# A change to a kernel

A Trainium2 kernel in raw Bass. Each change is traced through the code before it is run; then its result is given, and at the end why.

## The inputs

From the reference program:

~~~python
kernel_name = 'mk_conv_attn_hybrid_d2_conv_nchw128_r2_0b04b8'
~~~

The reference program's inputs, by name, type and shape:

~~~text
x: float32 [8, 64, 32, 32]
L0_conv_W_in: float32 [64, 256]
L0_conv_conv_w: float32 [128, 2]
L0_conv_conv_b: float32 [128]
L0_conv_W_x: float32 [128, 36]
L0_conv_W_dt: float32 [4, 128]
L0_conv_b_dt: float32 [128]
L0_conv_A_log: float32 [128, 16]
L0_conv_D: float32 [128]
L0_conv_W_out: float32 [128, 64]
L0_conv_gn_gamma: float32 [64]
L0_conv_gn_beta: float32 [64]
L1_attn_w_attn: float32 [64, 192]
L1_attn_w_proj: float32 [64, 64]
L1_ffn_router_w: float32 [64, 8]
L1_ffn_router_b: float32 [8]
L1_ffn_expert_w: float32 [8, 64, 64]
L1_ffn_expert_b: float32 [8, 64]
~~~

## The kernel

This version passes the check below. Parts that the changes do not touch are left out, as marked.

~~~python
import struct
from contextlib import ExitStack
import concourse.bass as bass
from concourse import mybir
F32 = mybir.dt.float32
BF16 = mybir.dt.bfloat16
ALU = mybir.AluOpType
ACT = mybir.ActivationFunctionType
AX = mybir.AxisListType
P = 128
BANK = 512
MASKED = -1e30
# ... lines 13 to 15 left out
class Batch:
    def __init__(self, register, offset):
# ... lines 18 to 20 left out
        self.is_first = register is None and offset == 0
class Signal:
    def __init__(self, ctx, nc, name, per, base=0):
        self.sem = ctx.enter_context(nc.semaphore(name))
# ... lines 25 to 27 left out
        constant = self.base + batch.offset * self.per + count
        return constant if batch.register is None else batch.register * self.per + constant
def mamba_attention_moe(nc, x, W_in, conv_w, conv_b, W_x, W_dt, b_dt, A_log, D, W_out, gn_gamma, gn_beta,
                        w_attn, w_proj, router_w, router_b, expert_w, expert_b, out):
    B, C, HH, WW = x.shape
    T = HH * WW
# ... lines 34 to 36 left out
    E = router_w.shape[1]
# ... lines 38 to 41 left out
    TB = T // P
# ... lines 43 to 50 left out
    K1 = C + 32
# ... lines 52 to 58 left out
    t1_dram = nc.dram_tensor("t1_dram", (B, P, TB * C), F32, kind="Internal").ap()
    zeros_dram = nc.dram_tensor("zeros_dram", (3, 4, T), BF16, kind="Internal").ap()
    max_parts_dram = nc.dram_tensor("max_parts_dram", (3 * H, T), BF16, kind="Internal").ap()
    with ExitStack() as ctx:
        def sb(name, shape, dt=F32):
            return ctx.enter_context(nc.sbuf_tensor(name, shape, dt))
        ps = ctx.enter_context(nc.psum_tensor("ps", [P, 8, BANK], F32))
        def banks(n, k=1):
            return ps[:, n:n + k, :].rearrange("p a b -> p (a b)")
        w_conv = sb("w_conv", [P, DI])
        w_z = sb("w_z", [P, DI])
        conv_rows = sb("conv_rows", [P, 2 * DI])
        conv_bias = sb("conv_bias", [P, 1])
        w_x = sb("w_x", [P, R + 2 * NS])
        w_x_dt_t = sb("w_x_dt_t", [R, P])
        w_dt = sb("w_dt", [R, DI])
        w_dt_full = sb("w_dt_full", [P, DI])
        dt_bias = sb("dt_bias", [P, 1])
        w_bc = sb("w_bc", [P, 2, NS, CH])
        a_scale = sb("a_scale", [P, NJ])
        d_skip = sb("d_skip", [P, 1])
        w_out = sb("w_out", [P, C])
        gn_gamma_half = sb("gn_gamma_half", [C, 1])
        gn_beta_half = sb("gn_beta_half", [C, 1])
        group_mean = sb("group_mean", [C, G, CG])
        w_qk = sb("w_qk", [K1, 2 * C])
        w_v = sb("w_v", [K1, C])
        w_o = sb("w_o", [C, C])
        w_router = sb("w_router", [K1, E])
        w_expert = sb("w_expert", [K1, E, C])
        ident = sb("ident", [P, P])
        ident_bf = sb("ident_bf", [P, P], BF16)
        mask_q = sb("mask_q", [P, P], BF16)
        mask_k = sb("mask_k", [P, P], BF16)
        pick = sb("pick", [P, JG, NS, CH], BF16)
        fold = sb("fold", [P, JG, GW])
        state_sum = sb("state_sum", [P, CH])
        minus_half = sb("minus_half", [P, TB])
        expert_start = sb("expert_start", [P, TB, E])
        xs = sb("xs", [P, T])
        xc = sb("xc", [P, T])
        z_gate = sb("z_gate", [P, T])
        b_rep = sb("b_rep", [P, T])
        c_rep = sb("c_rep", [P, T])
        dt_rows = sb("dt_rows", [P, NG, T], BF16)
        u_rows = sb("u_rows", [P, NG, T], BF16)
        decay = sb("decay", [P, 2, T])
        drive = sb("drive", [P, 3, T])
        state = sb("state", [P, 2, T])
        read = sb("read", [P, 2 * NG, T])
        rest = decay
        z_tanh = decay[:, 0, :]
        relu = drive[:, 0, :]
        silu_h, silu_t = drive[:, 1, :], drive[:, 2, :]
        softplus_a, softplus_b = state[:, 0, :], state[:, 1, :]
        y_skip, y = state[:, 0, :], state[:, 1, :]
        dt, u = read[:, 0, :], read[:, 1, :]
        x1, rest_qk = read[0:C, 2, :], read[:, 2, :]
        gn_h, gn_t = read[0:C, 3, :], read[0:C, 7, :]
        qk_part = [read[:, *place].bitcast(BF16) for place in ((3, slice(0, T // 2)), (3, slice(T // 2, T)),
                                                               (7, slice(0, T // 2)))]
        part = [read[:, 4 + i // 2, (i % 2) * (T // 2):(i % 2 + 1) * (T // 2)].bitcast(BF16) for i in range(6)]
        gn_stats = sb("gn_stats", [C, 2, 6])
        gn_mv = sb("gn_mv", [C, 2])
        gn_group = sb("gn_group", [C, 2])
        gn_v = sb("gn_v", [C, 5])
        residual = sb("residual", [C, T])
        t1 = sb("t1", [P, TB, C])
        t1_back = sb("t1_back", [P, TB, C])
        t2 = sb("t2", [P, TB, C])
        xcen = sb("xcen", [P, 2, TB, C])
        xn = sb("xn", [P, 2, TB, C])
        ln_s = sb("ln_s", [P, 2, 5, TB])
        xn_t = sb("xn_t", [K1, 2, T])
        v_aug = sb("v_aug", [P, TB, H, GW])
        q_stack = sb("q_stack", [P, H, T], BF16)
        k_stack = sb("k_stack", [P, H, T], BF16)
        row_max = sb("row_max", [P, TB, H])
        max_rest = sb("max_rest", [P, TB, H])
        max_parts = sb("max_parts", [P, TB, 3, H], BF16)
        max_t = sb("max_t", [3 * H, T], BF16)
        probs = sb("probs", [P, 2 * QUAD, BANK])
        acc_sb = sb("acc_sb", [P, 2, BANK])
        den = sb("den", [P, TB, H])
        attn = sb("attn", [P, TB, C])
        attn_t = xn_t[0:C, 1, :]
        moe_out = sb("moe_out", [P, TB, C])
        gate_m = sb("gate_m", [P, 4, TB])
        gate_e = sb("gate_e", [P, 10, TB, E])
        moe = sb("moe", [P, 2, E, C])
        x_out = moe[0:C, :, :, :].rearrange("p a e c -> p (a e c)")
        w_qk_by_head = z_gate[0:C, 0:2 * C]
        a_log, a_exp = z_gate[:, 2 * C:2 * C + NS], z_gate[:, 3 * C:3 * C + NS]
        chunk_of = z_gate[:, 4 * C:4 * C + NJ]
        a_spread = z_gate[:, T // 2:T // 2 + P].rearrange("p (n e) -> p n e", e=CH)
        weights_in = ctx.enter_context(nc.semaphore("weights_in"))
        masks_built = ctx.enter_context(nc.semaphore("masks_built"))
        dve_setup = ctx.enter_context(nc.semaphore("dve_setup"))
        pe_setup = ctx.enter_context(nc.semaphore("pe_setup"))
        act_setup = ctx.enter_context(nc.semaphore("act_setup"))
        pool_chain = ctx.enter_context(nc.semaphore("pool_chain"))
        zeros_set = ctx.enter_context(nc.semaphore("zeros_set"))
        zeros_out = ctx.enter_context(nc.semaphore("zeros_out"))
        LOADS, LATE_LOADS = 16, 7
        late_weights_in = ctx.enter_context(nc.semaphore("late_weights_in"))
        a_spread_ready = ctx.enter_context(nc.semaphore("a_spread_ready"))
        setup_dmas = [0]
        with nc.Block() as block:
            @block.sync
            def _(sp):
                sp.wait_ge(dve_setup, 5)
                def load(dst, src, strided=False):
                    sp.dma_start(dst, src, allow_slow_non_contiguous=strided).then_inc(weights_in, 16)
                    setup_dmas[0] += 1
                load(xs[0:C, :], xr[0, :, :])
                load(xs[C:2 * C, 1:T], xr[0, :, 0:T - 1])
                load(w_conv[0:C, :], W_in[:, 0:DI])
                load(w_conv[C:2 * C, :], W_in[:, 0:DI])
                load(w_z[0:C, :], W_in[:, DI:2 * DI])
                load(conv_rows[:, :], conv_w.rearrange("(a d) k -> a (d k)", a=1).to_broadcast([P, 2 * DI]))
                load(conv_bias[:, :], conv_b.rearrange("(d a) -> d a", a=1))
                load(w_x[:, :], W_x[:, :])
                load(w_x_dt_t[:, :], W_x[:, 0:R].rearrange("d r -> r d"), strided=True)
                load(w_dt[:, :], W_dt[:, :])
                load(dt_bias[:, :], b_dt.rearrange("(d a) -> d a", a=1))
                load(a_log, A_log[:, :])
                load(d_skip[:, :], D.rearrange("(d a) -> d a", a=1))
                load(gn_gamma_half[:, :], gn_gamma.rearrange("(d a) -> d a", a=1))
                load(gn_beta_half[:, :], gn_beta.rearrange("(d a) -> d a", a=1))
                load(w_qk_by_head, w_attn[:, 0:2 * C])
                assert setup_dmas[0] == LOADS
            @block.vector
            def _(dve):
                dve.memset(w_z[C:P, :], 0.0).then_inc(dve_setup, 1)
                dve.memset(w_qk[C:K1, :], 0.0).then_inc(dve_setup, 1)
                dve.memset(w_v[C:K1, :], 0.0).then_inc(dve_setup, 1)
                dve.memset(w_router[C:K1, :], 0.0).then_inc(dve_setup, 1)
                dve.memset(w_expert[C:K1, :, :], 0.0).then_inc(dve_setup, 1)
                dve.memset(xn_t[C:K1, :, :], 1.0).then_inc(dve_setup, 1)
                dve.memset(xs[C:2 * C, 0:1], 0.0).then_inc(dve_setup, 1)
                dve.memset(v_aug[:, :, :, DH:GW], 1.0).then_inc(dve_setup, 1)
                dve.memset(k_stack[64:P, :, :].bitcast(F32), TWO_BF16_ONES).then_inc(dve_setup, 1)
                dve.memset(minus_half[:, :], -0.5).then_inc(dve_setup, 1)
                dve.memset(expert_start[:, :, :], 1.0).then_inc(dve_setup, 1)
                dve.wait_ge(dve_setup, 11)
                dve.memset(expert_start[:, :, 0:1], 0.0).then_inc(dve_setup, 1)
                dve.wait_ge(weights_in, 16 * LOADS)
                conv_k = conv_rows[:, :].rearrange("p (d k) -> p k d", k=2)
                for rows, tap in ((slice(0, C), 1), (slice(C, 2 * C), 0)):
                    dve.scalar_tensor_tensor(w_conv[rows, :], w_conv[rows, :], 0.5, conv_k[rows, tap, :],
                                             ALU.mult, ALU.mult).then_inc(dve_setup, 1)
                for t in (w_z[0:C, :], conv_bias[:, :], gn_gamma_half[:, :], gn_beta_half[:, :]):
                    dve.tensor_scalar(t, t, 0.5, None, ALU.mult).then_inc(dve_setup, 1)
                dve.tensor_copy(w_qk[0:C, :].rearrange("p (s d h) -> p s d h", s=2, d=DH),
                                w_qk_by_head.rearrange("p (s h d) -> p s d h", s=2, d=DH)).then_inc(dve_setup, 1)
                for k in range(2):
                    cols = w_x[:, R + k * NS:R + (k + 1) * NS]
                    dve.tensor_copy(w_bc[:, k, :, :], cols.unsqueeze(2).to_broadcast([P, NS, CH]))\
                       .then_inc(dve_setup, 1)
                dve.wait_ge(pe_setup, 1)
                dve.tensor_copy(w_dt_full[:, :], ps[:, 0, 0:DI]).then_inc(dve_setup, 1)
                dve.wait_ge(masks_built, 1)
                dve.wait_ge(act_setup, 1)
                dve.tensor_tensor(a_spread, a_exp.unsqueeze(2).to_broadcast([P, NS, CH]),
                                  state_sum[:, :].unsqueeze(1).to_broadcast([P, NS, CH]), ALU.mult)\
                   .then_inc(a_spread_ready, 1)
                dve.wait_ge(pe_setup, 2)
                dve.tensor_scalar(a_scale[:, :], ps[:, 1, 0:NJ], -1.0, None, ALU.mult).then_inc(dve_setup, 1)
                for q in range(JG):
                    dve.tensor_copy(fold[:, q, q * CH:(q + 1) * CH], state_sum[:, :]).then_inc(dve_setup, 1)
# ... lines 229 to 233 left out
            def _(pe):
                pe.wait_ge(weights_in, 16 * LOADS)
                pe.matmul(ps[:, 0, 0:DI], w_x_dt_t[:, :], w_dt[:, :], start=True, stop=True).then_inc(pe_setup, 1)
                pe.wait_ge(a_spread_ready, 1)
                pe.matmul(ps[:, 1, 0:NJ], a_spread.rearrange("p n e -> p (n e)"), chunk_of, start=True, stop=True)\
                  .then_inc(pe_setup, 1)
            @block.gpsimd
            def _(pool):
# ... lines 242 to 246 left out
                def diagonal(tile, pattern, base, fill=1.0, op=ALU.not_equal, mult=1):
                    then(pool.affine_select(out=tile, in_=tile, pattern=pattern, compare_op=op, fill=fill,
                                            base=base, channel_multiplier=mult))
# ... lines 250 to 271 left out
        def signal(name, per, base=0):
            return Signal(ctx, nc, name, per, base)
        EARLY_STEPS = [(0, 0, 4), (1, 0, 2), (1, 2, 2)]
        SCORE_STEPS = EARLY_STEPS + [(i, h, 2 if i < QB else 1) for quad in range(H // QUAD) for i in range(TB)
# ... lines 276 to 330 left out
        expert_ps = signal("expert_ps", TB)
# ... lines 332 to 375 left out
        weighted = signal("weighted", TB)
        combined = signal("combined", TB)
# ... lines 378 to 388 left out
        held = {name: ctx.enter_context(nc.semaphore(f"held_{name}")) for name in ("pe", "dve", "sp")}
        def hold(engine, name):
            engine.sem_inc(held[name])
# ... lines 392 to 434 left out
        def add_softplus(engine, c):
            engine.wait_ge(softplus_steps.sem, softplus_steps.at(c, 3))
            engine.wait_ge(relued.sem, relued.at(c, 1))
            engine.tensor_tensor(dt, relu, softplus_a, ALU.add).then_inc(dt_ready.sem, 1)
        def make_u(engine, c):
            engine.wait_ge(dt_ready.sem, dt_ready.at(c, 1))
            engine.tensor_tensor(u, dt, xc[:, :], ALU.mult).then_inc(u_ready.sem, 1)
# ... lines 442 to 449 left out
        def scale(engine, n, batch):
            engine.tensor_tensor(xn[:, n, :, :], xcen[:, n, :, :],
                                 ln_s[:, n, 4, :].unsqueeze(2).to_broadcast([P, TB, C]), ALU.mult)\
                  .then_inc(xn_ready[n].sem, 1)
        with nc.Block() as block:
            @block.sync
            def _(sp):
                def program(a, c, p, b, f):
                    if p:
                        if not p.is_first:
                            sp.wait_ge(x1_ready.sem, x1_ready.at(p, 0))
                            hold(sp, "sp")
                        sp.dma_start(residual[:, :], xr[p.number, :, :]).then_inc(residual_in.sem, 16)
                    if a:
                        if c:
                            sp.wait_ge(z_ps.sem, z_ps.at(c, NH))
                            hold(sp, "sp")
                        if not a.is_first:
                            sp.dma_start(xs[0:C, :], xr[a.number, :, :]).then_inc(x_in.sem, 16)
                            sp.dma_start(xs[C:2 * C, 1:T], xr[a.number, :, 0:T - 1]).then_inc(x_in.sem, 16)
                    if f:
                        sp.wait_ge(t1_stored.sem, t1_stored.at(f, 16))
                        hold(sp, "sp")
                        sp.dma_start(t1_back[:, :, :].rearrange("p i c -> p (i c)"), t1_dram[f.number, :, :])\
                          .then_inc(t1_back_in.sem, 16)
                    if c:
                        for r, parts in enumerate((high_parts, mid_parts, low_parts)):
                            for n, (rows, arrived) in enumerate(((dt_rows, dt_rows_in), (u_rows, u_rows_in))):
                                sp.wait_ge(parts.sem, parts.at(c, n + 1))
                                hold(sp, "sp")
                                for g in range(NG):
                                    sp.dma_start(rows[32 * r:32 * (r + 1), g, :],
                                                 part[3 * n + r][GW * g:GW * (g + 1), :]).then_inc(arrived.sem, 16)
                    if p:
                        sp.wait_ge(t1_copied.sem, t1_copied.at(p, 1))
                        hold(sp, "sp")
                        sp.dma_start(t1_dram[p.number, :, :], t1[:, :, :].rearrange("p i c -> p (i c)"))\
                          .then_inc(t1_stored.sem, 16)
                        if not p.is_first:
                            for quad in range(2):
                                sp.wait_ge(stacks_in[quad].sem, stacks_in[quad].at(p, 0))
                                hold(sp, "sp")
                        for r, parts in enumerate((qk_high, qk_mid, qk_low)):
                            sp.wait_ge(parts.sem, parts.at(p, 1))
                            hold(sp, "sp")
# ... lines 495 to 498 left out
                    if b:
                        sp.wait_ge(max_t_copied.sem, max_t_copied.at(b, 1))
                        hold(sp, "sp")
                        sp.dma_start(max_parts_dram[:, :], max_t[:, :]).then_inc(max_t_out.sem, 16)
                        sp.wait_ge(max_t_out.sem, max_t_out.at(b, 16))
                        hold(sp, "sp")
                        sp.dma_start(q_stack[KQ - 3:KQ, :, :],
                                     max_parts_dram.rearrange("(r h) t -> r h t", h=H)).then_inc(max_in.sem, 16)
                    if p:
                        sp.wait_ge(qk_parts_out.sem, qk_parts_out.at(p, 16 * 8))
                        hold(sp, "sp")
                        for quad in range(2):
                            if b:
                                last_step = LAST_STEP[NH * quad + NH - 1]
                                sp.wait_ge(weights_ps.sem, weights_ps.at(b, QUAD * (last_step + 1)))
                                hold(sp, "sp")
                            heads = slice(quad * QUAD, (quad + 1) * QUAD)
                            sp.wait_ge(zeros_out, 16)
                            sp.dma_start(q_stack[KQ - 3:KQ, heads, :], zeros_dram[:, :, :])\
                              .then_inc(stacks_in[quad].sem, 16)
                            for shift in range(3):
                                rows = slice(3 * DH * shift, 3 * DH * (shift + 1))
                                for stack, src in ((q_stack, q_parts_dram[0:3, :, :]),
                                                   (k_stack, k_parts_dram[shift:shift + 3, :, :])):
                                    sp.dma_start(stack[rows, heads, :],
                                                 src.rearrange("a (d h) t -> (a d) h t", h=H)[:, heads, :])\
                                      .then_inc(stacks_in[quad].sem, 16)
                    if f:
                        sp.wait_ge(x_out_copied.sem, x_out_copied.at(f, NH))
                        hold(sp, "sp")
                        sp.dma_start(outr[f.number, :, :], x_out).then_inc(out_stored.sem, 16)
                def load_late(dst, src):
                    sp.dma_start(dst, src).then_inc(late_weights_in, 16)
                load_late(w_out[:, :], W_out[:, :])
                load_late(w_v[0:C, :], w_attn[:, 2 * C:3 * C])
                load_late(w_o[:, :], w_proj[:, :])
                load_late(w_router[0:C, :], router_w[:, :])
                load_late(w_router[C:C + 1, :], router_b.rearrange("(a e) -> a e", a=1))
                load_late(w_expert[0:C, :, :], expert_w.rearrange("e d c -> d e c"))
                load_late(w_expert[C:C + 1, :, :], expert_b.rearrange("(a e) c -> a e c", a=1))
                sp.wait_ge(zeros_set, 1)
                sp.dma_start(zeros_dram[:, :, :], q_stack[64:67, 0:QUAD, :]).then_inc(zeros_out, 16)
                pipeline(sp, program)
                sp.wait_ge(out_stored.sem, out_stored.at(Batch(None, B), 0))
            @block.gpsimd
            def _(pool):
                pool.sem_inc(out_stored.sem, out_stored.base)
                def inverse_root(n, batch):
                    pool.wait_ge(ln_var[n].sem, ln_var[n].at(batch, 1))
                    pool.tensor_tensor(ln_s[:, n, 4, :], ln_s[:, n, 3, :], minus_half[:, :], ALU.pow)\
                        .then_inc(ln_rstd[n].sem, 1)
                def program(_, c, p, b, f):
                    def gate_y():
                        pool.wait_ge(skipped.sem, skipped.at(p, 1))
                        pool.tensor_tensor(y, y_skip, z_gate[:, :], ALU.mult).then_inc(y_ready.sem, 1)
                    def group_inverse_root():
                        pool.wait_ge(gn_chain.sem, gn_chain.at(p, 7))
                        pool.tensor_tensor(gn_v[:, 1:2], gn_v[:, 0:1], minus_half[0:C, 0:1], ALU.pow)\
                            .then_inc(gn_rstd.sem, 1)
                    def add_residual():
                        pool.wait_ge(gn_gated.sem, gn_gated.at(p, 1))
                        pool.wait_ge(residual_in.sem, residual_in.at(p, 16))
                        pool.tensor_tensor(x1, x1, residual[:, :], ALU.add).then_inc(x1_ready.sem, 1)
# ... lines 562 to 568 left out
                    for batch, work in ((p, gate_y), (p, group_inverse_root),
                                        (c and b, lambda: add_softplus(pool, c)), (c and b, lambda: make_u(pool, c)),
                                        (p, add_residual), (c and b, lambda: less_high(pool, c, 0)),
                                        (c and b, lambda: less_high(pool, c, 1)), (p, normalise_first),
                                        (c and b, lambda: less_mid(pool, c, 0)),
                                        (c and b, lambda: less_mid(pool, c, 1)), (p, qk_less_mid)):
                        if batch:
                            work()
                    if c:
                        pool.wait_ge(c_copied.sem, c_copied.at(c, 1))
                        if p:
                            pool.wait_ge(qk_parts_out.sem, qk_parts_out.at(p, 16 * 8))
                    for k in range(NJ):
                        if c:
                            pool.wait_ge(scanned.sem, scanned.at(c, NH * (k + 1)))
                            if k >= 2 * NG:
                                pool.wait_ge(folded.sem, folded.at(c, NH * (k // NG - 1)))
                            pool.tensor_tensor(read[:, k % (2 * NG), :], state[:, k % 2, :], c_rep[:, :], ALU.mult)\
                                .then_inc(read_out.sem, 1)
                        if f and k == 1:
                            inverse_root(1, f)
                pipeline(pool, program)
            @block.scalar
            def _(act):
                def program(_, c, p, b, f):
                    def silu_argument():
                        act.wait_ge(conv_ps.sem, conv_ps.at(c, NH))
                        if p:
                            act.wait_ge(scanned.sem, scanned.at(c, 0))
                        act.activation(silu_h, banks(0, 2), ACT.Identity, bias=conv_bias[:, :])\
                           .then_inc(silu_parts.sem, 1)
                        act.activation(silu_t, banks(0, 2), ACT.Tanh, bias=conv_bias[:, :])\
                           .then_inc(silu_parts.sem, 1)
                    def gate_tanh():
                        act.wait_ge(z_ps.sem, z_ps.at(c, NH))
                        act.activation(z_tanh, banks(front_bank("z", b), 2), ACT.Tanh).then_inc(z_tanh_done.sem, 1)
                    def group_norm():
                        act.wait_ge(gn_bias.sem, gn_bias.at(p, 1))
                        act.activation(gn_h, banks(2, 2)[0:C, :], ACT.Identity, bias=gn_v[:, 4:5],
                                       scale=gn_v[:, 2:3]).then_inc(gn_parts.sem, 1)
                        act.activation(gn_t, banks(2, 2)[0:C, :], ACT.Tanh, bias=gn_v[:, 4:5],
                                       scale=gn_v[:, 2:3]).then_inc(gn_parts.sem, 1)
# ... lines 611 to 623 left out
                    def take_t1():
                        square(0, p)
                        if not p.is_first:
# ... lines 627 to 659 left out
                    def bank_of(user):
                        return banks(RING[places[user] % len(RING)])
                    def decay_unit(k2):
# ... lines 663 to 667 left out
                        act.activation(decay[:, k % 2, halves(h)], bank_of(("dt", k2)), ACT.Exp,
                                       scale=a_scale[:, j:j + 1])\
                           .then_inc(decayed.sem, 1)
                    def take_turn(turn):
                        kind, n = turn
                        from_bank = bank_of(turn)[0:C, :]
# ... lines 674 to 685 left out
                        elif kind == "out_t":
                            act.wait_ge(x_out_ps.sem, x_out_ps.at(f, n + 1))
                            act.copy(x_out[:, halves(n)], from_bank).then_inc(x_out_copied.sem, 1)
# ... lines 689 to 693 left out
                    def softmax_step(s, heads):
                        n, quad, half, j = KEY_STEPS[s]
                        w = BANK - max(0, j * P - half * BANK)
                        for hq in heads:
# ... lines 698 to 701 left out
                            act.activation(probs[:, e % (2 * QUAD), 0:w], bank_of(("scores", e))[:, 0:w],
# ... lines 703 to 705 left out
                    for s, units, turns in ROUNDS:
# ... lines 707 to 717 left out
                        if f:
                            for turn in turns:
                                take_turn(turn)
# ... lines 721 to 724 left out
            def _(dve):
                def program(_, c, p, b, f):
                    def gate_scan():
                        dve.wait_ge(folded.sem, folded.at(p, NH * JG))
                        dve.scalar_tensor_tensor(y_skip, xc[:, :], d_skip[:, :], banks(2, 2), ALU.mult, ALU.add)\
                           .then_inc(skipped.sem, 1)
                    def take_values():
                        if not b.is_first:
# ... lines 733 to 736 left out
                    def channel_statistics():
                        dve.wait_ge(out_ps.sem, out_ps.at(p, NH))
                        for h in range(NH):
                            dve.bn_stats(gn_stats[:, h, :], ps[0:C, 2 + h, :]).then_inc(gn_chain.sem, 1)
                        dve.wait_ge(gn_chain.sem, gn_chain.at(p, 2))
                        hold(dve, "dve")
                        dve.bn_aggr(gn_mv[:, :], gn_stats[:, :, :]).then_inc(gn_chain.sem, 1)
                        dve.wait_ge(gn_chain.sem, gn_chain.at(p, 3))
                        dve.scalar_tensor_tensor(gn_mv[:, 1:2], gn_mv[:, 0:1], gn_mv[:, 0:1], gn_mv[:, 1:2],
                                                 ALU.mult, ALU.add).then_inc(gn_chain.sem, 1)
                    mean, mean_sq = gn_group[:, 0:1], gn_group[:, 1:2]
                    def group_variance():
                        dve.wait_ge(gn_ps.sem, gn_ps.at(p, 1))
                        dve.tensor_copy(gn_group[:, :], ps[C:2 * C, 2, 0:2]).then_inc(gn_chain.sem, 1)
                        dve.wait_ge(gn_chain.sem, gn_chain.at(p, 5))
                        dve.scalar_tensor_tensor(gn_v[:, 3:4], mean, mean, mean_sq, ALU.mult, ALU.subtract)\
                           .then_inc(gn_chain.sem, 1)
                        dve.wait_ge(gn_chain.sem, gn_chain.at(p, 6))
                        dve.tensor_scalar(gn_v[:, 0:1], gn_v[:, 3:4], -1.0, GN_EPS, ALU.mult, ALU.add)\
                           .then_inc(gn_chain.sem, 1)
                    def group_scale():
                        dve.wait_ge(gn_rstd.sem, gn_rstd.at(p, 1))
                        dve.tensor_tensor(gn_v[:, 2:3], gn_v[:, 1:2], gn_gamma_half[:, :], ALU.mult)\
                           .then_inc(gn_chain.sem, 1)
                        dve.wait_ge(gn_chain.sem, gn_chain.at(p, 8))
                        dve.scalar_tensor_tensor(gn_v[:, 3:4], mean, gn_v[:, 2:3], gn_beta_half[:, :],
                                                 ALU.mult, ALU.subtract).then_inc(gn_chain.sem, 1)
                        dve.wait_ge(gn_chain.sem, gn_chain.at(p, 9))
                        dve.tensor_scalar(gn_v[:, 4:5], gn_v[:, 3:4], -1.0, None, ALU.mult)\
                           .then_inc(gn_bias.sem, 1)
                    def gate_group_norm():
                        dve.wait_ge(gn_parts.sem, gn_parts.at(p, 2))
                        dve.scalar_tensor_tensor(x1, gn_t, 1.0, gn_h, ALU.add, ALU.mult).then_inc(gn_gated.sem, 1)
                    def convolved():
# ... lines 771 to 773 left out
                        dve.scalar_tensor_tensor(xc[:, :], silu_t, 1.0, silu_h, ALU.add, ALU.mult)\
                           .then_inc(xc_ready.sem, 1)
                    def centre(n, batch, src):
                        dve.tensor_reduce(ln_s[:, n, 0, :], src, AX.X, ALU.add).then_inc(ln_chain[n].sem, 1)
                        dve.wait_ge(ln_chain[n].sem, ln_chain[n].at(batch, 1))
                        dve.tensor_scalar(ln_s[:, n, 1, :], ln_s[:, n, 0, :], 1.0 / C, None, ALU.mult)\
                           .then_inc(ln_chain[n].sem, 1)
                        dve.wait_ge(ln_chain[n].sem, ln_chain[n].at(batch, 2))
                        dve.tensor_tensor(xcen[:, n, :, :], src,
                                          ln_s[:, n, 1, :].unsqueeze(2).to_broadcast([P, TB, C]), ALU.subtract)\
                           .then_inc(centred[n].sem, 1)
                    def variance(n, batch):
                        dve.wait_ge(squared[n].sem, squared[n].at(batch, 1))
                        dve.tensor_reduce(ln_s[:, n, 2, :], xn[:, n, :, :], AX.X, ALU.add)\
                           .then_inc(ln_chain[n].sem, 1)
                        dve.wait_ge(ln_chain[n].sem, ln_chain[n].at(batch, 3))
                        dve.tensor_scalar(ln_s[:, n, 3, :], ln_s[:, n, 2, :], 1.0 / C, LN_EPS, ALU.mult, ALU.add)\
# ... lines 791 to 797 left out
                    def gated():
# ... lines 799 to 801 left out
                        dve.scalar_tensor_tensor(z_gate[:, :], z_tanh, 1.0, banks(front_bank("z", b), 2), ALU.add, ALU.mult)\
                           .then_inc(z_ready.sem, 1)
                    def row_maxima(s):
# ... lines 805 to 807 left out
                        dve.tensor_reduce(row_max[:, i, h0:h0 + nh], scores[:, :, 0:P * (i + 1)], AX.X, ALU.max,
# ... lines 809 to 836 left out
                    def bank_of(user):
                        return banks(RING[places[user] % len(RING)])
                    def early_maxima(n):
                        i, h0, nh = SCORE_STEPS[n]
                        dve.wait_ge(scores_ps.sem, scores_ps.at(p, n + 1))
                        scores = bank_of(("early", n))[:, 0:nh * P * (i + 1)].rearrange("p (h k) -> p h k", h=nh)
                        dve.tensor_reduce(row_max[:, i, h0:h0 + nh], scores, AX.X, ALU.max,
# ... lines 844 to 848 left out
                    def scan_half(k2):
# ... lines 850 to 856 left out
                        dve.tensor_tensor_scan(state[:, k % 2, halves(h)], decay[:, k % 2, halves(h)],
                                               bank_of(("u", k2)), state[:, k % 2, BANK - 1:BANK] if h else 0.0,
                                               ALU.mult, ALU.add).then_inc(scanned.sem, 1)
                    def drive_in_bank(k2):
                        dve.wait_ge(u_rep.sem, u_rep.at(c, k2 + 1))
                        dve.tensor_tensor(bank_of(("u", k2)), bank_of(("u", k2)), b_rep[:, halves(k2 % 2)],
                                          ALU.mult).then_inc(driven.sem, 1)
                    def scan(k):
# ... lines 865 to 868 left out
                        dve.tensor_tensor_scan(state[:, k % 2, :], decay[:, k % 2, :], drive[:, k % 3, :], 0.0,
                                               ALU.mult, ALU.add).then_inc(scanned.sem, NH)
                    def drive_unit(k2):
# ... lines 872 to 875 left out
                        dve.tensor_tensor(drive[:, k % 3, halves(h)], bank_of(("u", k2)), b_rep[:, halves(h)],
                                          ALU.mult)\
# ... lines 878 to 880 left out
                    def divide_heads(n):
# ... lines 882 to 885 left out
                        heads = bank_of(("heads", n)).rearrange("p (i h d) -> p i h d", i=QB, d=GW)
# ... lines 887 to 890 left out
                        dve.tensor_tensor(out_heads, heads[:, :, :, 0:DH],
                                          den[:, blocks, hs].unsqueeze(3).to_broadcast([P, QB, QUAD, DH]),
                                          ALU.mult).then_inc(attn_ready.sem, 1)
                    (shifted, ex, is_1, count_1, first, left, is_2, count_2, both, gate) = (
# ... lines 895 to 903 left out
                    def per_expert(t):
                        return t.unsqueeze(2).to_broadcast([P, TB, E])
                    def gates():
                        dve.wait_ge(gate_exped.sem, gate_exped.at(f, 1))
                        then(dve.tensor_reduce(top_1, ex, AX.X, ALU.max))
                        then(dve.tensor_tensor(is_1, ex, per_expert(top_1), ALU.is_ge))
                        then(dve.tensor_tensor_scan(flat(count_1), flat(expert_start[:, :, :]), flat(is_1), 0.0,
                                                    ALU.mult, ALU.add))
                        then(dve.scalar_tensor_tensor(first, count_1, 1.0, is_1, ALU.is_equal, ALU.mult))
                        then(dve.scalar_tensor_tensor(left, first, -2.0, ex, ALU.mult, ALU.add))
                        then(dve.tensor_reduce(top_2, left, AX.X, ALU.max))
                        then(dve.tensor_tensor(is_2, left, per_expert(top_2), ALU.is_ge))
                        then(dve.tensor_tensor_scan(flat(count_2), flat(expert_start[:, :, :]), flat(is_2), 0.0,
                                                    ALU.mult, ALU.add))
                        then(dve.scalar_tensor_tensor(both, count_2, 1.0, is_2, ALU.is_equal, ALU.mult))
                        then(dve.tensor_tensor(both, both, first, ALU.add))
                        then(dve.tensor_tensor(top, top_1, top_2, ALU.add))
                        then(dve.reciprocal(inverse, top))
                        then(dve.tensor_tensor(both, both, ex, ALU.mult))
                        then(dve.tensor_tensor(gate, both, per_expert(inverse), ALU.mult))
                    def take_turn(turn):
                        kind, n = turn
                        if kind == "proj":
                            dve.wait_ge(proj_ps.sem, proj_ps.at(f, 1))
                            dve.wait_ge(t1_back_in.sem, t1_back_in.at(f, 16))
                            attended = bank_of(turn).rearrange("p (i c) -> p i c", c=C)
                            dve.tensor_tensor(t2[:, :, :], t1_back[:, :, :], attended, ALU.add)\
                               .then_inc(t2_ready.sem, 1)
                            dve.wait_ge(t2_ready.sem, t2_ready.at(f, 1))
                            centre(1, f, t2[:, :, :])
                        elif kind == "router":
                            dve.wait_ge(router_ps.sem, router_ps.at(f, 1))
                            logits = bank_of(turn)[:, 0:TB * E].rearrange("p (i e) -> p i e", e=E)
                            then(dve.tensor_reduce(top, logits, AX.X, ALU.max))
                            dve.tensor_tensor(shifted, logits, per_expert(top), ALU.subtract)\
                               .then_inc(gate_centred.sem, 1)
                        elif kind == "expert":
                            dve.wait_ge(expert_ps.sem, expert_ps.at(f, n + 1))
                            if n >= 2:
                                dve.wait_ge(combined.sem, combined.at(f, n - 1))
                            else:
                                dve.wait_ge(out_stored.sem, out_stored.at(f, 0))
                            dve.tensor_tensor(moe[:, n % 2, :, :], bank_of(turn).rearrange("p (e c) -> p e c", c=C),
                                              gate[:, n, :].unsqueeze(2).to_broadcast([P, E, C]), ALU.mult)\
                               .then_inc(weighted.sem, 1)
                            dve.wait_ge(weighted.sem, weighted.at(f, n + 1))
                            dve.tensor_reduce(moe_out[:, n, :], moe[:, n % 2, :, :].rearrange("p e c -> p c e"),
                                              AX.X, ALU.add).then_inc(combined.sem, 1)
                            if n == TB - 1:
                                dve.wait_ge(combined.sem, combined.at(f, TB))
                                dve.tensor_tensor(moe_out[:, :, :], moe_out[:, :, :], t2[:, :, :], ALU.add)\
                                   .then_inc(x2_ready.sem, 1)
                    def scale_second():
                        dve.wait_ge(ln_rstd[1].sem, ln_rstd[1].at(f, 1))
                        scale(dve, 1, f)
                    between = ((VARIANCE_AT, lambda: variance(1, f)), (SCALE_AT, scale_second), (GATES_AT, gates))
                    if c:
                        dve.wait_ge(b_copied.sem, b_copied.at(c, 1))
                    for n, (s, units, turns) in enumerate(ROUNDS):
                        if c:
                            for k2 in units:
                                if b:
                                    drive_unit(k2)
                                else:
                                    drive_in_bank(k2)
                                    scan_half(k2)
                        if b and n == 0:
                            take_max_t()
                        if f:
                            for turn in turns:
                                take_turn(turn)
# ... lines 975 to 991 left out
            def _(pe):
# ... lines 993 to 997 left out
                def program(_, c, p, b, f):
                    def project(weights, src, bank, h, rows=P):
                        return pe.matmul(ps[0:rows, bank + h, :], weights, src[:, halves(h)], start=True, stop=True)
# ... lines 1001 to 1004 left out
                    def by_tokens(src, weights, dst, width):
                        for i in range(TB):
# ... lines 1007 to 1009 left out
                    def fold_round(batch, q, h):
                        pe.wait_ge(read_out.sem, read_out.at(batch, NG * (q + 1)))
                        for g in range(NG):
                            k = NG * q + g
                            last = pe.matmul(ps[GW * g:GW * (g + 1), 2 + h, :], fold[:, q, :],
# ... lines 1015 to 1023 left out
                    def out_projection(h):
                        if p.is_first and h == 0:
                            pe.wait_ge(late_weights_in, 16 * LATE_LOADS)
                        pe.wait_ge(y_ready.sem, y_ready.at(p, 1))
                        project(w_out[:, :], y, 2, h, C).then_inc(out_ps.sem, 1)
                    def group_mean_product(_):
                        pe.wait_ge(gn_chain.sem, gn_chain.at(p, 4))
                        hold(pe, "pe")
                        pe.matmul(ps[C:2 * C, 2, 0:2], group_mean[:, :, :].rearrange("p g c -> p (g c)"), gn_mv[:, :],
                                  start=True, stop=True).then_inc(gn_ps.sem, 1)
                    def x1_to_tokens(_):
                        pe.wait_ge(x1_ready.sem, x1_ready.at(p, 1))
                        hold(pe, "pe")
                        for i in range(TB):
                            last = pe.transpose(banks(2)[:, i * C:(i + 1) * C], x1[:, tokens(i)], ident[0:C, 0:C])
                        last.then_inc(t1_ps.sem, 1)
                    def xn_to_channels(h):
                        pe.wait_ge(t1_copied.sem, t1_copied.at(p, 1))
                        pe.wait_ge(xn_ready[0].sem, xn_ready[0].at(p, 1))
                        hold(pe, "pe")
# ... lines 1044 to 1048 left out
                    def convolution(h):
                        if not c.is_first:
# ... lines 1051 to 1076 left out
                    def score_step(s):
# ... lines 1078 to 1080 left out
                        for hh in range(nh):
                            for h in range(i // QB + 1):
# ... lines 1083 to 1086 left out
                                last = pe.matmul(ps[:, bank, 0:w], q_stack[:, h0 + hh, tokens(i)],
                                                 k_stack[:, h0 + hh, h * BANK:h * BANK + w],
                                                 start=True, stop=not diagonal)
                                if diagonal:
                                    last = pe.matmul(ps[:, bank, w - P:w], ident_bf[:, :], mask_q[:, :],
# ... lines 1092 to 1098 left out
                    for s in range(NSCORE):
# ... lines 1100 to 1103 left out
                        if b and s >= NEARLY:
                            if s == SECOND_QUAD:
                                pe.wait_ge(stacks_in[1].sem, stacks_in[1].at(b, 16 * 7))
                            if s == NEARLY and not b.is_first:
# ... lines 1108 to 1120 left out
                    def turn_maxima():
                        pe.wait_ge(max_parts_ready.sem, max_parts_ready.at(b, 1))
                        for i in range(TB):
# ... lines 1124 to 1142 left out
                    def unit(k2):
                        if k2 == 0:
                            if c.is_first:
# ... lines 1146 to 1152 left out
                    def take_turn(turn):
                        kind, n = turn
                        half_blocks = range(n * QB, (n + 1) * QB)
                        bank = free_bank(turn)
                        if turn == users[0]:
                            if not b:
                                pe.wait_ge(x_out_copied.sem, x_out_copied.at(f, 0))
                        if kind == "attn_t":
                            pe.wait_ge(attn_ready.sem, attn_ready.at(f, len(GROUPS)))
                            hold(pe, "pe")
                            to_channels(attn, half_blocks, bank).then_inc(attn_t_ps.sem, 1)
                        elif kind == "proj":
                            pe.wait_ge(attn_t_copied.sem, attn_t_copied.at(f, NH))
                            by_tokens(attn_t, w_o[:, :], bank, C).then_inc(proj_ps.sem, 1)
                        elif kind == "xn_t":
                            pe.wait_ge(xn_ready[1].sem, xn_ready[1].at(f, 1))
                            hold(pe, "pe")
                            to_channels(xn[:, 1, :, :], half_blocks, bank).then_inc(xnt_ps[1].sem, 1)
                        elif kind == "router":
                            pe.wait_ge(xnt_copied[1].sem, xnt_copied[1].at(f, NH))
                            by_tokens(xn_t[:, 1, :], w_router[:, :], bank, E).then_inc(router_ps.sem, 1)
                        elif kind == "expert":
                            pe.matmul(bank, xn_t[:, 1, tokens(n)],
                                      w_expert[:, :, :].rearrange("p e c -> p (e c)"), start=True, stop=True)\
                              .then_inc(expert_ps.sem, 1)
                        else:
                            pe.wait_ge(x2_ready.sem, x2_ready.at(f, 1))
                            hold(pe, "pe")
                            to_channels(moe_out, half_blocks, bank).then_inc(x_out_ps.sem, 1)
                    def weigh(s, heads):
                        n, quad, half, j = KEY_STEPS[s]
                        lo = max(half * BANK, j * P)
                        w = (half + 1) * BANK - lo
                        diagonal = lo == j * P
                        for hq in heads:
                            head, bank = quad * QUAD + hq, free_bank(("scores", QUAD * s + hq))
                            last = pe.matmul(bank[:, 0:w], k_stack[:, head, tokens(j)],
                                             q_stack[:, head, lo:lo + w], start=True, stop=not diagonal)
                            if diagonal:
                                last = pe.matmul(bank[:, 0:P], ident_bf[:, :], mask_k[:, :],
                                                 start=False, stop=True)
                            last.then_inc(weights_ps.sem, 1)
                    def add_values(s):
                        n, quad, half, j = KEY_STEPS[s]
# ... lines 1197 to 1200 left out
                        for hq in range(QUAD):
                            last = pe.matmul(ps[GW * hq:GW * (hq + 1), ACC, lo:BANK],
# ... lines 1203 to 1215 left out
                    for n, (s, units, turns) in enumerate(ROUNDS):
# ... lines 1217 to 1239 left out
                        if f:
                            for turn in turns:
                                take_turn(turn)
# ... lines 1243 to 1270 left out
~~~

## The check

Each version is built for the chip and then run in the instruction-level simulator with its race detector on. The run must end, and the outputs must be finite and agree with the reference within bounds. A version can fail by a data race, a semaphore race, a deadlock, NaN or inf, wrong values, a read of memory that it has not written, or a refusal by the build. The simulator fills memory that was never written with NaN and refuses most reads of bytes that still belong to an earlier tile. The race detector takes semaphore waits and drains, with what follows from them, as order. Queue order serves between TensorE's matmuls and transposes, except in the row-tile case below; on another engine it does not order a compute instruction's write after an earlier compute instruction's read, whatever the distance. It also counts as data races, when nothing orders them, two engines on one PSUM bank and 32-partition quadrant, reads included; two matmuls from different row tiles of one tiling mode into one bank and quadrant; and two Pool instructions in which different Q7 cores both read or both write the same 16 partitions, the cores being counted from each operand's start partition. A wait on an engine's compute instruction covers its earlier compute instructions. Most reads of SBUF or PSUM bytes last written under another tensor's name are refused, padding included.

## Change 1, to the kernel above

~~~diff
--- before.py
+++ after.py
@@ -199,6 +199,7 @@
                 dve.memset(v_aug[:, :, :, DH:GW], 1.0).then_inc(dve_setup, 1)
                 dve.memset(k_stack[64:P, :, :].bitcast(F32), TWO_BF16_ONES).then_inc(dve_setup, 1)
                 dve.memset(minus_half[:, :], -0.5).then_inc(dve_setup, 1)
+                dve.tensor_tensor_reduce(minus_half[:, :], ps[:, 3, 0:TB], minus_half[:, :], 1.0, -1e30, ALU.add, ALU.max, ln_s[:, 0, 0, 0:1]).then_inc(dve_setup, 1)
                 dve.memset(expert_start[:, :, :], 1.0).then_inc(dve_setup, 1)
                 dve.wait_ge(dve_setup, 11)
                 dve.memset(expert_start[:, :, 0:1], 0.0).then_inc(dve_setup, 1)
~~~

### Trace

1. One hunk, one added line in the vector setup block, between the memset of `minus_half` and the memset of `expert_start`. It adds a `tensor_tensor_reduce` with output `minus_half[:, :]`, inputs `ps[:, 3, 0:TB]` (PSUM bank 3) and `minus_half[:, :]`, constants 1.0 and -1e30, ops add and max, an accumulator output `ln_s[:, 0, 0, 0:1]`, and one more `dve_setup` increment. No wait is added.

2. Operands. `minus_half` is [P, TB] F32 and `ps[:, 3, 0:TB]` is [P, TB] F32, so the shapes agree. `ln_s` is [P, 2, 5, TB], so the accumulator slice is [P, 1]. Does the engine accept the mix? The Trainium skill's PSUM page allows VectorE at most one tensor input from PSUM, and only one is there; both outputs are 4-byte SBUF. All operands start at partition 0. Whether the builder takes these positional arguments in this order is not shown by any printed line. No refusal follows from the operand rules.

3. Neighbours on the same engine. The line before is `dve.memset(minus_half[:, :], -0.5).then_inc(dve_setup, 1)`. By count it is increment 10: `w_z` 1, `w_qk` 2, `w_v` 3, `w_router` 4, `w_expert` 5, `xn_t` 6, `xs` 7, `v_aug` 8, `k_stack` 9, `minus_half` 10. The new instruction reads and rewrites the same bytes as increment 11. Does anything order that read after the memset's write? No `wait_ge` or drain stands between them; the first DVE wait in the block, `dve.wait_ge(dve_setup, 11)`, comes two instructions later. The Trainium skill's VectorE page says that the per-op pipeline drain does not make a same-engine read-after-write safe and that a semaphore removes the hazard. The check takes only waits and explicit drains as order on this engine. So the read and the second write of `minus_half` are unordered with the memset, on every schedule.

4. The wait value. Before the change, `expert_start`'s memset was increment 11, and `dve.wait_ge(dve_setup, 11)` placed it before `dve.memset(expert_start[:, :, 0:1], 0.0)`. Now the reduce is 11 and the memset is 12. Does the wait still cover that memset? Value 11 is reached when the reduce finishes, with the memset of `expert_start` possibly in flight. The second memset writes column 0 of the same bytes. That is a second unordered pair, write against write.

5. The other early waiter. `sp.wait_ge(dve_setup, 5)` is met by the fifth memset, ahead of the addition, so its meaning does not move. The remaining increments come from the same engine; further waits on `dve_setup` may be in lines 229 to 233, which are left out. The printed code shows no deadlock, because every threshold is still reached with one extra increment available.

6. Who writes `ps` bank 3 before this read? In the setup block PE writes `ps[:, 0, 0:DI]` and `ps[:, 1, 0:NJ]`, banks 0 and 1, both after `weights_in` or `a_spread_ready`. Bank 3 is filled only in the second block, for example by `fold_round` at `2 + h` with h = 1. So the read takes unwritten PSUM, NaN in the simulator. No bank conflict arises with the PE setup products, since their banks differ.

7. Would the values survive? The sum is written over `minus_half`, which Pool uses as the exponent in `ALU.pow` for `inverse_root` and `group_inverse_root`. NaN there would reach every normalisation if the simulator let the read through. Even with zeros in bank 3 the exponent would stay -0.5, so the damage rests on the contents of bank 3.

8. The accumulator write. `ln_s[:, 0, 0, 0:1]` is rewritten by `centre(0, ...)` in the next block before it is read, so the stray value there does no harm by itself.

9. Weighing. Two unordered pairs (steps 3 and 4) hold on every schedule, and the first sits on the added instruction itself, as does the unwritten read of step 6. The same instruction meets both; the missing order against the memset directly before it, repeated at `expert_start`, is the expected first report, with the unwritten PSUM read as the nearest rival. The forecast is failure by a data race.

Verdict before the run: it fails with a data race (chance of passing: 2 in 100).

### Result

The version failed with a data race.

~~~text
RaceCondition: Single-core race (core 0)
READ(minus_half) without proper synchronization with prior op WRITE(minus_half) which is DVE instruction #10, but this READ is only synchronized with DVE instructions through #0.
Prior Instruction I-80 : DVE Memset out=[dt.float32@minus_half_set:[[8, 128], [1, 8]]] mode=Const constant=3204448256  update:S[dve_setup]++1
Current Instruction I-81 : DVE TENSOR_TENSOR_REDUCE_ADD_MAX out=[dt.float32@minus_half_set:[[8, 128], [1, 8]], dt.float32@ln_s_set:[[80, 128], [1, 1]]] in=[dt.float32@ps_set+1536:[[4096, 128], [1, 8]], dt.float32@minus_half_set:[[8, 128], [1, 8]], -1000000000000000000000000000000, 1] isa_opcode=174 verify=True op_name=TENSOR_TENSOR_REDUCE_ADD_MAX rd1_en=True subdim=0 shape=CustomDveShape.TTSS imm2=0.0 row=1 perf_max=0 stateful=False 
~~~

## Trying a fix

Step 3 found this fault: the added reduce is I-81, reading `minus_half` behind I-80, DVE instruction #10, with DVE order only through #0. Steps 4 and 6 add the shifted count and unwritten bank 3. The repair needs a zeroed bank, a wait and the old count.

~~~diff
--- before.py
+++ after.py
@@ -199,8 +199,9 @@
                 dve.memset(v_aug[:, :, :, DH:GW], 1.0).then_inc(dve_setup, 1)
                 dve.memset(k_stack[64:P, :, :].bitcast(F32), TWO_BF16_ONES).then_inc(dve_setup, 1)
+                dve.memset(ps[:, 3, 0:TB], 0.0)
                 dve.memset(minus_half[:, :], -0.5).then_inc(dve_setup, 1)
-                dve.tensor_tensor_reduce(minus_half[:, :], ps[:, 3, 0:TB], minus_half[:, :], 1.0, -1e30, ALU.add, ALU.max, ln_s[:, 0, 0, 0:1]).then_inc(dve_setup, 1)
                 dve.memset(expert_start[:, :, :], 1.0).then_inc(dve_setup, 1)
                 dve.wait_ge(dve_setup, 11)
+                dve.tensor_tensor_reduce(minus_half[:, :], ps[:, 3, 0:TB], minus_half[:, :], 1.0, -1e30, ALU.add, ALU.max, ln_s[:, 0, 0, 0:1])
                 dve.memset(expert_start[:, :, 0:1], 0.0).then_inc(dve_setup, 1)
                 dve.wait_ge(weights_in, 16 * LOADS)
~~~

The wait at 11 again counts the `expert_start` memset and covers both inputs of the reduce. Zero plus -0.5 keeps the exponent. Every `dve_setup` number returns to its old value, so left-out waits keep their meaning, and the later `a_spread_ready` increment covers the reduce. The remaining risks are how the instruction applies its two constants, and a left-out setup line that touches bank 3 or `minus_half`; both seem small. Chance of passing: 88 in 100.

The patched version passed the check.

The pass bears out the wait, the zeroed bank and the restored count together; none was tested alone, and the patched version was not run on a chip. The patch cures the fault with the wait that stood there already. It gives up the reduce's own `dve_setup` increment, and zero added to -0.5 leaves the exponent as it was. The accumulator value in `ln_s` is not tested. No other printed place needs mending.

## Why change 1 failed

The deciding rule is in the check's text, which takes waits and drains as order. The Trainium skill's VectorE page agrees: the drain after each operation does not make a same-engine read-after-write safe. Before the change no printed setup line read `minus_half`, so its memset needed no wait there.

A chip would likely be harmed (not run): that page reports stale reads on trn2 when consecutive VectorE operations have no semaphore between them. By the PSUM page, bank 3 would also hold whatever an earlier kernel left, or 0.0 for the first kernel of a fresh process, and that would be added into the exponent used in `ALU.pow`.

The trace in hindsight. The forecast was right. Step 3 decided it, by its count of increments and its finding that no wait stands before the reduce.

Step 6's "Bank 3 is filled only in the second block" and step 8's claim that `centre(0, ...)` rewrites the slice before it is read rest in part on left-out lines. Step 2 left the builder's argument order open; the message settles that the instruction was built, as `TENSOR_TENSOR_REDUCE_ADD_MAX`.

The other faults, the `expert_start` pair of step 4 and the bank 3 read of step 6, were not reported, since the run stopped at the race on `minus_half`. The patched version has neither: the wait at 11 counts the `expert_start` memset again, and bank 3 is zeroed before the reduce reads it.

To carry over. When an instruction that increments a semaphore is inserted into a VectorE sequence, check that a wait or a drain separates it from the last write of each operand it reads and from earlier accesses to the bytes it writes. Check that every operand it reads has been written at all, and recount the fixed thresholds, on every engine, of waits on that semaphore that counted later increments.
